# A change to a kernel

A Trainium2 kernel in raw Bass. Each change is traced through the code before it is run; then its result is given, and at the end why.

## The inputs

The reference program's inputs, by name, type and shape:

~~~text
x: float32 [64, 64, 1024]
cond_512: float32 [64, 128]
L0_cond_weights: float32 [4, 64, 64, 3]
L0_cond_biases: float32 [4, 64]
L0_cond_mod_w: float32 [4, 64, 128]
L0_cond_mod_b: float32 [4, 64]
L0_attn_Lambda_ri: float32 [64, 2]
L0_attn_p_ri: float32 [64, 2]
L0_attn_q_ri: float32 [64, 2]
L0_attn_Vc_ri: float32 [64, 64, 2]
L0_attn_Ct_ri: float32 [1, 64, 2]
L0_attn_Bp: float32 [64, 1]
L0_attn_D: float32 [1]
L0_attn_log_step: float32 [1]
L0_cond2_weights: float32 [4, 64, 64, 3]
L0_cond2_biases: float32 [4, 64]
L0_cond2_mod_w: float32 [4, 64, 128]
L0_cond2_mod_b: float32 [4, 64]
L0_ffn_W_base: float32 [1024, 1024]
L0_ffn_b_base: float32 [1024]
L0_ffn_W_router: float32 [8, 1024]
L0_ffn_A: float32 [8, 16, 1024]
L0_ffn_B: float32 [8, 1024, 16]
~~~

## The kernel

This version passes the check below. Parts that the changes do not touch are left out, as marked.

~~~python
import itertools
from contextlib import ExitStack
import numpy as np
import concourse.bass as bass
from concourse import mybir
F32 = mybir.dt.float32
FR = mybir.dt.float32r
I32 = mybir.dt.int32
U32 = mybir.dt.uint32
ALU = mybir.AluOpType
ACT = mybir.ActivationFunctionType
AX = mybir.AxisListType
B, C, L = 64, 64, 1024
# ... lines 14 to 16 left out
TILES = B // 2
# ... lines 18 to 22 left out
H = L // 2
Q = L // 4
EVEN = Q + 2
WCOLS = L + ER + E
# ... lines 27 to 36 left out
NCM = 2 * KW
EB = 32
APW = 516
T_IN, T_S1, T_B1, T_S3, T_B2, T_S2, T_B3, T_S4, T_BETA, T_BETA4, T_C0, T_C1, NTAB = range(13)
GATE = 10
# ... lines 42 to 47 stand in the diff
ALL = slice(0, P)
def constants():
    k = np.arange(L)
    om = np.exp(-2j * np.pi * k / L)
    om[L // 2] = -1.0
# ... lines 53 to 58 left out
    tw = np.exp(2j * np.pi * np.outer(k2, k1) / L)
    outer = np.exp(2j * np.pi * np.outer(k1, k1) / 8) / L
# ... lines 61 to 116 left out
def build(nc, d, out):
    with ExitStack() as ctx:
        def sb(name, shape, dt=F32, c=ctx):
            return c.enter_context(nc.sbuf_tensor(name, shape, dt))
        def sem(name):
            return ctx.enter_context(nc.semaphore(name))
        sh = Shared()
        sh.psum = [ctx.enter_context(nc.psum_tensor(f"psum{i}", [P, 2, 512], F32)) for i in range(4)]
        sh.kpad = nc.dram_tensor("kpad", [1, PAD + L], F32, kind="Internal").ap()
        sh.x1d = nc.dram_tensor("x1d", [TILES, P, 2, H], F32, kind="Internal").ap()
        sh.ident = sb("ident", [P, P])
        sh.m0f = sb("m0f", [P, 2, 2, P])
        sh.m0_h = sb("m0_h", [P, 2, 2, P], FR)
        sh.m0_l = sb("m0_l", [P, 2, 2, P], FR)
        sh.cm_h = sb("cm_h", [P, 2, NCM, P], FR)
        sh.cm_l = sb("cm_l", [P, 2, NCM, P], FR)
        sh.em1 = sb("em1", [P, 2, 2, P])
        sh.em2 = sb("em2", [P, 2, 2, C])
        sh.em3 = sb("em3", [P, 2, 3, C])
        sh.w3T = sb("w3T", [P, 2, KW, C])
        sh.tabs = sb("tabs", [P, 2, NTAB, B])
        sh.tabp = sb("tabp", [P, 2, 2, TILES])
        sh.vec = sb("vec", [P, 2, 2, NL])
# ... lines 140 to 146 stand in the diff
        sh.xin = sb("xin", [P, 2, H])
        sh.vfix = sb("vfix", [P, 2, B, 2])
        sh.apad_h = sb("apad_h", [P, 2, B, 4], FR)
        sh.apad_l = sb("apad_l", [P, 2, B, 4], FR)
        sh.xg = sb("xg", [P, EB, 8])
        sh.xe = sb("xe", [P, EB, 2, 7])
        sh.apadf = sb("apadf", [P, EB, 4])
        sh.et = sb("et", [P, EB, 2, 6])
        sh.ae = sh.et[:, :, :, 0:5]
        sh.de = sb("de", [P, EB, 2, 9])
        sh.ee = sb("ee", [P, EB, 2, 4])
        sh.xin_in = sem("xin_in")
        sh.edge_pads = sem("edge_pads")
        sh.edge_in = sem("edge_in")
        sh.edge_scaled, sh.edge_laid = sem("edge_scaled"), sem("edge_laid")
        sh.pe_edge = sem("pe_edge")
        sh.edge_a, sh.edge_up, sh.edge_mid = sem("edge_a"), sem("edge_up"), sem("edge_mid")
        sh.edge_first = sem("edge_first")
        sh.edge_step = sem("edge_step")
        sh.edge_steps = 0
        sh.edge_read = {}
        sh.pool_step = sem("pool_step")
        sh.pool_steps = 0
        sh.apad_ready, sh.vfix_ready = sem("apad_ready"), sem("vfix_ready")
# ... lines 171 to 185 left out
def edge_lay(nc, pool, sh, e):
    pool.wait_ge(sh.edge_scaled, e + 1)
    if e:
        pool.wait_ge(sh.pe_edge, 4 * (e - 1) + 1)
    xg = sh.xg[:, :, :].rearrange("p b (s n) -> p b s n", s=2)
    for n, (to, s, k, frm, i) in enumerate(edge_pairs()):
        ins = nc.gpsimd.tensor_copy(sh.xe[to, :, s, k], xg[frm, :, s, i])
# ... lines 193 to 200 left out
    for to, s, k, frm, i in edge_pairs():
        ins = nc.scalar.activation(sh.xe[to, :, s, k], xg[frm, :, s, i], ACT.Copy)
    ins.then_inc(sh.edge_laid, 1)
def edge_pe0(nc, pe, sh, e, bank):
    pe.wait_ge(sh.edge_laid, e + 1)
    for q in range(2):
        ins = nc.tensor.matmul(bank[:, 0:EB * 10], sh.m0f[:, e // 2, q, :], sh.xe[:, :, :, 2 * q:2 * q + 5],
                               start=q == 0, stop=q == 1)
    ins.then_inc(sh.pe_edge, 1)
def edge_pe1(nc, pe, sh, e, bank):
    pe.wait_ge(sh.edge_a, e + 1)
    for q in range(2):
        ins = nc.tensor.matmul(bank[:, 0:EB * 8], sh.em1[:, e // 2, q, :], sh.ae[:, :, :, q:q + 4], start=q == 0, stop=q == 1)
    ins.then_inc(sh.pe_edge, 1)
def edge_pe2(nc, pe, sh, e, bank):
    pe.wait_ge(sh.edge_up, e + 1)
    for q in range(2):
        ins = nc.tensor.matmul(bank[LOW, 0:EB * 12], sh.em2[:, e // 2, q, :],
                               view(flat4(sh.de), q, (18, EB), (11, 2), (1, 6)), start=q == 0, stop=q == 1)
    ins.then_inc(sh.pe_edge, 1)
def edge_pe3(nc, pe, sh, e, bank):
    pe.wait_ge(sh.edge_mid, e + 1)
    for q in range(3):
        ins = nc.tensor.matmul(bank[LOW, 0:EB * 4], sh.em3[:, e // 2, q, :], sh.ee[:, :, :, q:q + 2], start=q == 0, stop=q == 2)
    ins.then_inc(sh.pe_edge, 1)
def edge_link(ve, sh, ins, read=None):
    sh.edge_steps += 1
    if read is not None:
        sh.edge_read[read] = sh.edge_steps
    ins.then_inc(sh.edge_step, 1)
    ve.wait_ge(sh.edge_step, sh.edge_steps)
def edge_tab(sh, e, i, n, rows=ALL):
# ... lines 233 to 242 left out
def edge_ve0(nc, ve, sh, e, bank):
    V, c, g = nc.vector, e // 2, EB * (e % 2)
    ve.wait_ge(sh.pe_edge, 4 * e + 1)
# ... lines 246 to 255 left out
    V.tensor_tensor(sh.apad_l[:, c, g:g + EB, :], sh.apadf[:, :, :], sh.apad_h[:, c, g:g + EB, :].bitcast(F32),
                    ALU.subtract).then_inc(sh.apad_ready, 1)
# ... lines 258 to 260 left out
        for src, odd in ((LOW, 0), (HIGH, 1)):
# ... lines 262 to 265 left out
def edge_ve1(nc, ve, sh, e, bank):
    V = nc.vector
    ve.wait_ge(sh.pe_edge, 4 * e + 2)
# ... lines 269 to 276 left out
    ins = V.tensor_tensor(corner, corner, sh.tabs[:, e // 2, T_C0:T_C0 + 2, g:g + EB].rearrange("p s b -> p b s"), ALU.add)
# ... lines 278 to 282 left out
        for src, odd in ((LOW, 0), (HIGH, 1)):
# ... lines 284 to 286 left out
def edge_ve2(nc, ve, sh, e, bank):
    V = nc.vector
    ve.wait_ge(sh.pe_edge, 4 * e + 3)
# ... lines 290 to 293 left out
        ins = V.tensor_tensor(view(flat4(sh.ee), 1, (8, EB), (3, 2), (1, 3), rows=half), et[:, :, :, odd:6:2],
                              edge_tab(sh, e, T_B3, 3, LOW), ALU.add)
    ins.then_inc(sh.edge_mid, 1)
def edge_ve3(nc, ve, sh, e, bank):
    V, c, g = nc.vector, e // 2, EB * (e % 2)
    ve.wait_ge(sh.pe_edge, 4 * e + 4)
# ... lines 300 to 303 left out
        ins = V.tensor_scalar(sh.vfix[half, c, g:g + EB, :], et[:, :, :, odd], sh.vec[LOW, 1, c, 3:4], None, ALU.add)
    ins.then_inc(sh.vfix_ready, 1)
def program(nc, d, out, sb, sem, sh):
    psum, ident, m0f, m0_h, m0_l, cm_h, cm_l, w3T = sh.psum, sh.ident, sh.m0f, sh.m0_h, sh.m0_l, sh.cm_h, sh.cm_l, sh.w3T
    tabs, tabp, iota8, vec = sh.tabs, sh.tabp, sh.iota8, sh.vec
    bt_h, bt_l, toep_h, toep_l = sh.bt_h, sh.bt_l, sh.toep_h, sh.toep_l
    xin, x1d = sh.xin, sh.x1d
# ... lines 311 to 313 left out
    xs_h = sb("xs_h", [P, 2, H + 2], FR)
    xs_l = sb("xs_l", [P, 2, H + 2], FR)
    a_h = sb("a_h", [P, 2, APW], FR)
    a_l = sb("a_l", [P, 2, APW], FR)
    vbuf = sb("vbuf", [P, 2 * H + 2 * Q])
# ... lines 319 to 329 left out
    as_h = sb("as_h", [P, 2, Q + 1], FR)
    as_l = sb("as_l", [P, 2, Q + 1], FR)
    a_f = sb("a_f", [P, 2, Q])
# ... lines 333 to 424 left out
    xin_in = sh.xin_in
    xr_in, x1r_in, x1_out, out_done = sem("xr_in"), sem("x1r_in"), sem("x1_out"), sem("out_done")
    vm_in, vm_hi, vm_lo = [sem("vm_in0"), sem("vm_in1")], sem("vm_hi"), sem("vm_lo")
    vs_sum, vs_hi, vs_lo = sem("vs_sum"), sem("vs_hi"), sem("vs_lo")
# ... lines 429 to 434 stand in the diff
    pair_done, pair_out, third_done, third_out = sem("pair_done"), sem("pair_out"), sem("third_done"), sem("third_out")
    v3_odd, v3_val, v3_fix, tr_done = sem("v3_odd"), sem("v3_val"), sem("v3_fix"), sem("tr_done")
    in_scaled = sem("in_scaled")
    u_hi, u_lo = sem("u_hi"), sem("u_lo")
# ... lines 439 to 447 left out
    ps_x, ps_y = psum[2], psum[3]
    ps_pair, ps_third = ps_y[:, 0, :], ps_y[:, 1, :]
# ... lines 450 to 455 left out
    def at(g, n=1, i=0):
        return n * g + i + 1
    def here(*tiles_):
        return all(0 <= g <= LAST for g in tiles_)
    def place(g):
        return g // TILES, g % TILES
    def one(t):
        return slice(t, t + 1)
    def batch(t, b):
        return slice(2 * t + b, 2 * t + b + 1)
# ... lines 466 to 472 left out
    def turn_is(i, *which):
        return i in which
# ... lines 475 to 480 left out
    def group(g):
        return g // (TILES // 2) if g % (TILES // 2) == 0 else None
# ... lines 483 to 488 left out
    def fold(buf, sums):
        slots, tasks = iter(range(8)), []
        for to, half, terms in sums:
            spare = [buf[half, P * n:P * n + P].rearrange("p (c o) -> p c o", c=2) for n in itertools.islice(slots, len(terms) - 1)]
            tasks.append((to, [(w, f, at_) for (w, f), at_ in zip(terms, [to] + spare)]))
        return tasks
    def fold1():
        return fold(xr[:, :, :].rearrange("p q n -> p (q n)"),
                    [(sh.em1[hs, :, q, HALF[p]], hs,
                      [(w1[hs, :, k, :], UP[2 * o + 1 - p + k]) for k in range(KW) if 0 <= 2 * o + 1 - p + k < 4])
                     for hs, q, o in ((LOW, 0, 0), (HIGH, 0, -1), (LOW, 1, 1)) for p in range(2)])
    def fold3():
        return fold(xo[:, :],
                    [(sh.em3[HALF[i % 2], :, i // 2, :], HALF[i % 2],
# ... lines 503 to 508 stand in the diff
        return here(g) and place(g)[0] == 0
    def second(g):
        return here(g) and place(g)[0] == 1
    def chunk(i):
        return 0 <= i - CHUNK_TURN < CHUNKS
    with nc.Block() as block:
        @block.sync
        def _(sp):
            def loads():
# ... lines 518 to 522 left out
                sp.dma_start(xin[:, :, :], d["x_ph"][0]).then_inc(xin_in, 16)
                sp.dma_start(xgA[:, :, :].rearrange("p a b -> p (a b)"), d["x_ends"]).then_inc(ends_in, 16)
                sp.dma_start(m0f[:, :, :, :].rearrange("p a b c -> p (a b c)"), d["m0"]).then_inc(m0_in, 16)
# ... lines 526 to 539 left out
            def body(i):
# ... lines 541 to 559 left out
                if here(i + 2) and not turn_is(i, -2):
                    s, t = place(i + 2)
                    sp.wait_ge(in_lo, at(i + 1))
                    src = d["x_ph"] if s == 0 else x1d
                    sp.dma_start(xin[:, :, :], src[one(t), :, :, :].rearrange("t p b n -> (t p) b n")).then_inc(xin_in, 16)
# ... lines 565 to 569 left out
                if second(i - 1):
                    _, t = place(i - 1)
                    if t == 0:
                        sp.wait_ge(x1_out, 32 * TILES)
# ... lines 574 to 599 left out
                if turn_is(i, TILES):
                    sp.wait_ge(s_lo, TILES)
                    sp.dma_start(xo[:, :], d["ffn_B"]).then_inc(bt_in, 16)
                if second(i - 1):
# ... lines 604 to 608 left out
                    sp.dma_start(xo[:, :], d["b_base"].broadcast_to([P, L])).then_inc(bbase_in, 16)
# ... lines 610 to 612 left out
            def ends(g):
                sp.wait_ge(x1_out, 32 * (TILES // 2 if g == 0 else TILES))
                sp.wait_ge(sh.edge_laid, 2 + g)
                for s in range(2):
                    for b in range(2):
                        src = x1d[16 * g:16 * g + 16, :, b, (H - 4) * s:(H - 4) * s + 4].rearrange("t p n -> p t n")
                        sp.dma_start(sh.xg[:, b:EB:2, 4 * s:4 * s + 4], src).then_inc(sh.edge_in, 16)
            iterations(sp, body)
            sp.wait_ge(out_done, 16 * (TILES - 1) + 16 * len(sums))
        @block.gpsimd
        def _(pool):
            G = nc.gpsimd
            G.memset(zero[:, :], 0.0).then_inc(zero_set, 1)
# ... lines 626 to 628 left out
            G.memset(flat4(sh.em1), 0.0).then_inc(sh.edge_pads, 1)
# ... lines 630 to 637 left out
            def squares(c):
                pool.wait_ge(wT1_in if c else wT_in, 16)
                w = wT[:, c, :, :, :].rearrange("p l k o -> p (l k o)")
                G.tensor_tensor(wsq[:, c, :, :, :].rearrange("p l k o -> p (l k o)"), w, w, ALU.mult).then_inc(wsq_step, 1)
                pool.wait_ge(wsq_step, 2 * c + 1)
                G.tensor_tensor(wsq[:, c, :, 0, :], wsq[:, c, :, 0, :], wsq[:, c, :, 1, :], ALU.add).then_inc(wsq_step, 1)
# ... lines 644 to 668 left out
            G.tensor_tensor(m0_l[:, :, :, :], m0f[:, :, :, :], m0_h[:, :, :, :].bitcast(F32), ALU.subtract).then_inc(mats_lo, 1)
            def folded(n, tasks):
                pool.wait_ge(em_first, n)
                pool.wait_ge(in_lo, 1)
# ... lines 673 to 680 left out
            def combined(g):
                pool.wait_ge(pair_out, at(g, 2, 1))
                pool.wait_ge(third_out, at(g, 2, 1))
                G.tensor_tensor(v3[:, :, 1:H:2], v3[:, :, 1:H:2], by_odd, ALU.subtract).then_inc(v3_odd, 1)
                pool.wait_ge(v3_odd, at(g, 2, 0))
                G.tensor_tensor(v3[:, :, 1:H - 1:2], v3[:, :, 1:H - 1:2], v3[:, :, 2:H:2], ALU.subtract).then_inc(v3_odd, 1)
                pool.wait_ge(v3_odd, at(g, 2, 1))
                G.tensor_tensor(v3[:, :, 0:H:2], v3[:, :, 0:H:2], by_odd, ALU.add).then_inc(v3_val, 1)
            def sum_low(g):
                pool.wait_ge(s_hi, at(g))
                G.tensor_tensor(s_l[:, :, :].rearrange("m j (b c) -> m j b c", b=2), s_sum,
                                s_h[:, :, :].rearrange("m j (b c) -> m j b c", b=2).bitcast(F32), ALU.subtract).then_inc(s_lo, 1)
            def pair_sums(g):
                pool.wait_ge(vm_lo, at(g, 2, 1))
                G.tensor_tensor(vs_f, vm_f[:, :, :, 0, :], vm_f[:, :, :, 1, :], ALU.add).then_inc(vs_sum, 1)
            def pair_sums_low(g):
                pool.wait_ge(vs_hi, at(g))
                if g:
# ... lines 699 to 709 stand in the diff
                if here(i):
                    pair_sums_low(i)
                if first(i - 1):
# ... lines 713 to 718 stand in the diff
                    pool.wait_ge(x1r_in, 32 * (t + 1))
                    G.tensor_tensor(xo[:, :].rearrange("p (n q) -> p n q", q=2), xr[:, :, :].rearrange("p q n -> p n q"),
                                    xo[:, :].rearrange("p (n q) -> p n q", q=2), ALU.add).then_inc(xo_ready, 1)
                for e in edges(i, 2):
                    edge_lay(nc, pool, sh, e)
                if turn_is(i, 3):
                    squares(1)
                if turn_is(i, 4):
                    mats_low(1)
                if turn_is(i, 5):
                    tap_sums(1)
                if turn_is(i, -1):
                    folded(1, fold1())
                    folded(2, fold3())
                    inputs(1)
# ... lines 734 to 743 stand in the diff
        def _(act):
            A = nc.scalar.activation
            def loads():
                act.dma_start(wT[:, 0, :, :, :].rearrange("p l k o -> p (l k o)"), d["w_t"][:, 0:NL * KW * C]).then_inc(wT_in, 16)
# ... lines 748 to 756 left out
            def roots_of(c):
                act.wait_ge(var_ready, c + 1)
                A(dema[:, c, :, :], demt[:, c, :, :], ACT.Sqrt).then_inc(root_ready, 1)
            def mats_high(c):
                act.wait_ge(cm1_in if c else cm_in, 16)
                A(cm_h[:, c, :, :], cmf[:, c, :, :], ACT.Copy).then_inc(mats_hi, 1)
# ... lines 763 to 767 left out
            def rate_times_roots():
                act.wait_ge(rate_ready, 1)
                act.wait_ge(roots_in, 16)
                A(den, roots[:, 0:2, :], ACT.Copy, scale=stp[:, 4:5]).then_inc(rate_out, 1)
            def toeplitz():
                act.wait_ge(pe_toep, 1)
                act.wait_ge(kcol_pad, 1)
                A(kcol[:, 1:L + 1].rearrange("p (a b) -> p a b", a=2), ps_toep, ACT.Copy).then_inc(kcol_ready, 1)
# ... lines 776 to 779 left out
                A(toep_h[:, 0, :], kcol[:, 1:L + 1:2], ACT.Copy).then_inc(toep_hi, 1)
            def toeplitz_differences():
                act.wait_ge(tdif_ready, 1)
                A(toep_h[:, 1:3, :], tdif[:, :, :], ACT.Copy).then_inc(toep_hi, 1)
# ... lines 784 to 789 left out
            A(m0_h[:, :, :, :], m0f[:, :, :, :], ACT.Copy).then_inc(mats_hi, 1)
# ... lines 791 to 796 left out
            def tab(c, t, b, i):
                return tabs[:, c, i, batch(t, b)]
            def scaled3(g):
                c, t = place(g)
# ... lines 801 to 803 left out
                A(x3_h[:, :], w3T[:, c, :, :].rearrange("p k o -> p (k o)"), ACT.Copy, scale=tabp[:, c, 0, one(t)])\
                    .then_inc(x3_hi, 1)
            def composed1(g):
                c, t = place(g)
                act.wait_ge(step1_done, at(g))
                A(c1_h[:, :], ps_step[:, 0:5 * C], ACT.Copy, scale=tabp[:, c, 1, one(t)]).then_inc(c1_hi, 1)
            def composed2(g):
                for b in range(2):
                    act.wait_ge(vm_in[b], 32 * (g + 1))
                    if g:
                        act.wait_ge(pair_done, at(g - 1, 2, b))
# ... lines 815 to 820 stand in the diff
                A(vs_h[:, :, :, :], vs_f, ACT.Copy).then_inc(vs_hi, 1)
            def inputs(g):
                c, t = place(g)
                act.wait_ge(xin_in, 16 * (g + 1))
                for b in range(2):
                    ins = A(xin[:, b, :], xin[:, b, :], ACT.Copy, scale=tab(c, t, b, T_IN))
# ... lines 827 to 833 stand in the diff
                    act.wait_ge(l0_done, at(g, 2, b))
                    if b == 0 and g:
                        act.wait_ge(as_lo, at(g - 1))
                    if b == 0 and group(g) is not None:
                        act.wait_ge(sh.apad_ready, group(g) + 1)
                    A(a_f[:, b, 0:1], sh.apad_h[:, c, batch(t, b), 1].bitcast(F32), ACT.Identity,
                      bias=sh.apad_l[:, c, batch(t, b), 1].bitcast(F32))
                    A(a_f[:, b, 1:Q], ps_x[:, b, 2:H:2], ACT.Copy, scale=tab(c, t, b, T_S1)).then_inc(a_odd, 1)
                    A(by_parity(a_h, b), ps_x[:, b, :].rearrange("p (m r) -> p r m", r=2), ACT.Copy, scale=tab(c, t, b, T_S1))\
                        .then_inc(a_hi, 1)
            def pads(g):
                c, t = place(g)
                act.wait_ge(a_hi, at(g, 2, 1))
                act.wait_ge(a_lo, at(g, 2, 1))
                for to, pad in ((a_h, sh.apad_h), (a_l, sh.apad_l)):
                    whole = to[:, :, :].rearrange("p b n -> p (b n)")
                    ins = A(view(whole, 0, (APW, 2), (Q + 1, 2), (1, 2)),
                            pad[:, c, batches(t), :].rearrange("p b (s n) -> p b s n", s=2).bitcast(F32), ACT.Copy)
                ins.then_inc(a_pad, 1)
            def row_ends(g):
                c, t = place(g)
                act.wait_ge(v3_val, at(g))
                if group(g) is not None:
                    act.wait_ge(sh.vfix_ready, group(g) + 1)
                A(v3[:, :, 0:H:H - 1], sh.vfix[:, c, batches(t), :], ACT.Copy).then_inc(v3_fix, 1)
# ... lines 859 to 864 stand in the diff
                  scale=tab(c, t, b, T_S4), bias=tab(c, t, b, T_BETA)).then_inc(pair_out, 1)
            def third_evacuated(g):
                c, t = place(g)
                act.wait_ge(third_done, at(g, 2, 1))
                for b in range(2):
                    A(v3[:, b, 1:H:2], ps_third[:, Q * b:Q * b + Q], ACT.Identity, scale=tab(c, t, b, T_S4),
                      bias=tab(c, t, b, T_BETA4)).then_inc(third_out, 1)
            def turned(g):
                act.wait_ge(tr_done, at(g))
                if by_blocks(g):
                    act.wait_ge(pe_out, place(g)[1])
                A(u_h[:, :, :, :].rearrange("m k b c -> m b k c"), ps_x[:, :, :].rearrange("m b (k c) -> m b k c", c=C), ACT.Copy)\
                    .then_inc(u_hi, 1)
            def odd_times(g):
                A(s_odd.rearrange("m j b c -> m b j c"),
                  ps_x[:, :, :].rearrange("m b (j q c) -> m b j q c", q=2, c=C)[:, :, 0:3, 0, :], ACT.Copy).then_inc(odd_out, 1)
            def first_turns():
# ... lines 882 to 887 left out
                A(tmp, den, ACT.Square).then_inc(sq_ready, 1)
# ... lines 889 to 910 left out
            def body(i):
# ... lines 912 to 921 left out
                if here(i):
                    pair_evacuated(i, 0)
                if here(i + 2):
                    scaled3(i + 2)
                if first(i - 1):
                    act.wait_ge(sum_ready, at(i - 1))
                    A(s_h[:, :, :].rearrange("m j (b c) -> m j b c", b=2), s_sum, ACT.Copy).then_inc(s_hi, 1)
                if turn_is(i, 1):
                    toeplitz_differences()
                if here(i):
                    pair_evacuated(i, 1)
                    third_evacuated(i)
                if turn_is(i, TILES + 1):
# ... lines 935 to 947 stand in the diff
                if second(i - 1):
                    _, t = place(i - 1)
# ... lines 950 to 957 stand in the diff
                    act.wait_ge(wst_in, 16 * (n + 1))
# ... lines 959 to 964 stand in the diff
                    roots_of(1)
            first_turns()
            for i in range(1, 66):
                body(i)
        @block.vector
        def _(ve):
# ... lines 971 to 1017 left out
            def through(c, l):
                ve.wait_ge(pe_beta, 3 * c + l + 1)
                x_, ps = xmid[:, c, :], ps_beta[c][:, B * l:B * l + B]
                scale, shift = ((T_S2, T_B2), (T_S3, T_B3), (T_S4, None))[l]
                link(V.tensor_tensor(x_, ps, tabs[:, c, scale, :], ALU.mult))
                beta_read[c, l] = steps[0]
                if l < 2:
                    V.tensor_tensor(x_, x_, tabs[:, c, shift, :], ALU.add).then_inc(beta_ready, 1)
                else:
                    link(V.tensor_tensor(x_, x_, vec[:, 1, c, 3:4].to_broadcast([P, B]), ALU.add))
                    V.tensor_scalar(tabs[:, c, T_BETA, :], x_, 0.5, None, ALU.mult)
                    V.tensor_scalar(tabs[:, c, T_BETA4, :], x_, 2.0, None, ALU.mult).then_inc(beta_tab, 1)
# ... lines 1030 to 1035 left out
            def state_vectors():
# ... lines 1037 to 1043 left out
                for xr_, xim, re, im, nim in XS:
                    V.scalar_tensor_tensor(out=re, in0=yv[:, :, 1], scalar=xim, in1=re, op0=ALU.mult, op1=ALU.add)
                    last = V.scalar_tensor_tensor(out=nim, in0=yv[:, :, 0], scalar=xim, in1=im, op0=ALU.mult,
# ... lines 1047 to 1103 left out
            def transfer():
# ... lines 1105 to 1121 left out
                for c in range(2):
                    last = V.tensor_tensor(Y[10 + c], F[0][c], Y[8 + c], ALU.subtract)
# ... lines 1124 to 1141 left out
            def toeplitz():
                ve.wait_ge(kcol_ready, 1)
                V.tensor_tensor(tdif[:, 0, :], kcol[:, 0:L:2], kcol[:, 1:L + 1:2], ALU.subtract)
                V.tensor_tensor(tdif[:, 1, :], kcol[:, 2:L + 2:2], kcol[:, 1:L + 1:2], ALU.subtract).then_inc(tdif_ready, 1)
# ... lines 1146 to 1150 left out
                V.tensor_tensor(toep_l[:, 0, :], kcol[:, 1:L + 1:2], toep_h[:, 0, :].bitcast(F32), ALU.subtract).then_inc(toep_lo, 1)
            def toeplitz_differences():
                ve.wait_ge(tdif_ready, 1)
                ve.wait_ge(toep_hi, 2)
                V.tensor_tensor(toep_l[:, 1:3, :], tdif[:, :, :], toep_h[:, 1:3, :].bitcast(F32), ALU.subtract).then_inc(toep_lo, 1)
            def scaled3(g):
                c, t = place(g)
                ve.wait_ge(x3_hi, at(g))
                V.scalar_tensor_tensor(out=x3_l[:, :], in0=w3T[:, c, :, :].rearrange("p k o -> p (k o)"),
                                       scalar=tabp[:, c, 0, one(t)], in1=x3_h[:, :].bitcast(F32),
                                       op0=ALU.mult, op1=ALU.subtract).then_inc(x3_lo, 1)
            def composed1(g):
                c, t = place(g)
                ve.wait_ge(c1_hi, at(g))
                V.scalar_tensor_tensor(out=c1_l[:, :], in0=ps_step[:, 0:5 * C], scalar=tabp[:, c, 1, one(t)],
                                       in1=c1_h[:, :].bitcast(F32), op0=ALU.mult, op1=ALU.subtract).then_inc(c1_lo, 1)
# ... lines 1167 to 1177 left out
            def taps(g, n0, n1):
                src = ps_step[:, 0:7 * C].rearrange("p (k c) -> p k c", c=C)
                todo = ((0, 0, 6), (6, 2, 6), (2, 0, 6), (1, 1, 5), (4, 0, 6), (3, 1, 5), (6, 0, 0), (5, 1, 5))
                for n, (j, k0, k1) in list(enumerate(todo))[n0:n1]:
                    to = vv[:, (k0 + j) // 2:(k1 + j) // 2 + 1, :]
                    if n < 2:
                        V.tensor_scalar(to, src[:, k0:k1 + 1:2, :], BOTH[j], None, ALU.mult).then_inc(blur, 1)
# ... lines 1185 to 1188 left out
            def composed2(g):
                for b in range(2):
                    ve.wait_ge(vm_hi, at(g, 2, b))
                    V.tensor_tensor(vm_l[:, b, :], vm_ff[:, b, :], vm_h[:, b, :].bitcast(F32), ALU.subtract).then_inc(vm_lo, 1)
            def layer0(g):
                c, t = place(g)
                for b in range(2):
                    ve.wait_ge(a_hi, at(g, 2, b))
                    V.scalar_tensor_tensor(out=by_parity(a_l, b), in0=ps_x[:, b, :].rearrange("p (m r) -> p r m", r=2),
                                           scalar=tabs[:, c, T_S1, batch(t, b)], in1=by_parity(a_h, b).bitcast(F32),
                                           op0=ALU.mult, op1=ALU.subtract).then_inc(a_lo, 1)
                ve.wait_ge(a_odd, at(g, 2, 1))
                for b in range(2):
                    ins = V.scalar_tensor_tensor(out=a_f[:, b, :], in0=ps_x[:, b, 1:H:2],
# ... lines 1203 to 1208 stand in the diff
                    ve.wait_ge(odd_out, at(g))
                V.tensor_tensor(u_l[:, :, :, :].rearrange("m k b c -> m b k c"),
                                ps_x[:, :, :].rearrange("m b (k c) -> m b k c", c=C),
                                u_h[:, :, :, :].rearrange("m k b c -> m b k c").bitcast(F32), ALU.subtract).then_inc(u_lo, 1)
# ... lines 1213 to 1220 stand in the diff
                                      v3[frm, :, :].rearrange("p b (k n) -> p b k n", n=P)[:, :, :, to])
                if n1 == 16:
                    ins.then_inc(tr_done, 1)
            def even_and_odd(g):
                V.tensor_tensor(s_sum.rearrange("m j b c -> m b j c"),
                                ps_x[:, :, :].rearrange("m b (j q c) -> m b j q c", q=2, c=C)[:, :, 0:3, 1, :],
                                s_odd.rearrange("m j b c -> m b j c"), ALU.add).then_inc(sum_ready, 1)
            def residual(g):
                ve.wait_ge(xr_in, 16 * (g + 1))
                ve.wait_ge(s4_tail, at(g))
                V.tensor_tensor(xr[:, :, 3 * P:H], ps_tail.rearrange("p (q n) -> p q n", q=2), xr[:, :, 3 * P:H], ALU.add)\
# ... lines 1232 to 1234 left out
                V.tensor_tensor(xr[:, :, :], ps_p.unsqueeze(1).to_broadcast([P, 2, H]), xr[:, :, :], ALU.add)\
# ... lines 1236 to 1249 left out
            def router_end(k):
                g = GATE * k
                V.tensor_tensor(gate[:, 0:1], top[:, 1:2], top[:, 0:1], ALU.subtract).then_inc(gate_step, 1)
# ... lines 1253 to 1271 left out
            def lora(k):
# ... lines 1273 to 1275 left out
                V.tensor_tensor(hwT_l, ps_hwT, hwT_h.bitcast(F32), ALU.subtract).then_inc(hwT_lo, 1)
# ... lines 1277 to 1355 left out
            def body(i):
# ... lines 1357 to 1362 left out
                if here(i + 1):
                    blurs(i + 1)
                if here(i + 2):
                    scaled3(i + 2)
                if turn_is(i, 1):
                    toeplitz_differences()
                if chunk(i - 1):
                    n = i - 1 - CHUNK_TURN
                    o = slice(n * CHUNK, (n + 1) * CHUNK)
                    ve.wait_ge(w_hi, n + 1)
                    V.tensor_tensor(wt_l[:, o], wst[:, :], wt_h[:, o].bitcast(F32), ALU.subtract).then_inc(w_lo, 1)
                if turn_is(i, TILES + 1):
                    ve.wait_ge(bt_hi, 1)
                    V.scalar_tensor_tensor(out=bt_l, in0=xo[:, :], scalar=LORA, in1=bt_h.bitcast(F32),
# ... lines 1377 to 1383 stand in the diff
                if by_blocks(i):
                    turn(i, 0, 4)
                if second(i - 1):
                    router_begin(place(i - 1)[1])
                if by_blocks(i):
# ... lines 1389 to 1394 stand in the diff
                    residual(i - 1)
                if here(i + 2):
                    composed1(i + 2)
                if second(i - 1):
                    lora(place(i - 1)[1])
                if by_blocks(i):
                    turn(i, 10, 16)
                if second(i - 1):
                    output(place(i - 1)[1])
# ... lines 1404 to 1407 left out
        def _(pe):
            def product(to, parts, first_, last):
                ins = None
                for n, (stat_h, stat_l, mov_h, mov_l) in enumerate(parts):
                    end = last and n == len(parts) - 1
                    nc.tensor.matmul(to, stat_h, mov_h, start=first_ and n == 0, stop=False, skip_group_check=True)
                    nc.tensor.matmul(to, stat_h, mov_l, start=False, stop=False, skip_group_check=True)
                    ins = nc.tensor.matmul(to, stat_l, mov_h, start=False, stop=end, skip_group_check=True)
                return ins
# ... lines 1417 to 1428 left out
            def constant(c, l):
                pe.wait_ge(wsum_step, 2 * c + 2)
                pe.wait_ge(beta_ready, 3 * c + l + 1)
                nc.tensor.matmul(ps_beta[c][:, B * l:B * l + B], wsum[:, l, c, :, :].rearrange("p a b -> p (a b)"),
                                 xmid[LOW, c, :] if l else tabs[LOW, c, T_B1, :], start=True, stop=True).then_inc(pe_beta, 1)
# ... lines 1434 to 1456 left out
            styles(0)
            demod(0)
            def layer0(g):
                c, _ = place(g)
# ... lines 1461 to 1466 stand in the diff
            def step1(g):
                c, _ = place(g)
                if g in (0, TILES):
                    pe.wait_ge(mats_lo, 1 if g == 0 else 3)
                pe.wait_ge(x3_lo, at(g))
                for k in range(KW):
                    ins = product(ps_step[:, C * k:C * (k + KW)], [(cm_h[:, c, k, :], cm_l[:, c, k, :], x3_h[:, :], x3_l[:, :])],
                                  k == 0, k == KW - 1)
                ins.then_inc(step1_done, 1)
            def step2(g):
                c, _ = place(g)
                pe.wait_ge(c1_lo, at(g))
                for k in (2, 1, 0):
                    ins = product(ps_step[:, C * (2 - k):C * (7 - k)],
                                  [(cm_h[:, c, KW + k, :], cm_l[:, c, KW + k, :], c1_h[:, :], c1_l[:, :])], k == 2, k == 0)
                ins.then_inc(step2_done, 1)
            def pair(g, b):
                if b == 0:
                    pe.wait_ge(a_pad, at(g))
                else:
                    pe.wait_ge(pair_out, at(g, 2, 0))
# ... lines 1488 to 1494 left out
            def third(g, b):
                if b == 0:
                    pe.wait_ge(as_lo, at(g))
# ... lines 1498 to 1508 left out
            def s4(g, i):
                pe.wait_ge(pair_out, at(g + 1, 2, 1))
# ... lines 1511 to 1558 left out
            def first_turns():
# ... lines 1560 to 1586 left out
                pe.wait_ge(a_lo, at(1, 2, 1))
                pe.wait_ge(as_sum, at(1))
                turn(0)
            def body(i):
# ... lines 1591 to 1600 left out
                for k, stage in enumerate((edge_pe0, edge_pe1, edge_pe2, edge_pe3)):
                    for e in edges(i, 3 + k):
                        if i - 2 < TILES:
                            pe.wait_ge(x1_ready, i - 1)
                        else:
                            pe.wait_ge(out_ready, i - 1 - TILES)
# ... lines 1607 to 1628 left out
                if second(i - 1):
# ... lines 1630 to 1634 left out
                    if t == 0:
                        pe.wait_ge(x1_ready, TILES)
                        pe.wait_ge(w_lo, CHUNKS)
                    elif not turn_is(i - 1, LAST):
                        pe.wait_ge(out_ready, t)
                    (ffn_by_parts(i - 1) if turn_is(i - 1, LAST) else ffn(0)).then_inc(pe_gate, 1)
                    if turn_is(i - 1, LAST):
                        pe.wait_ge(out_part, 3)
                    ffn(1)
                if here(i + 2):
                    if here(i + 1):
                        pe.wait_ge(blur, at(i + 1, NBLUR, NBLUR - 1))
                    step1(i + 2)
                if second(i - 1):
                    _, t = place(i - 1)
                    if by_blocks(i):
                        edges_read(i)
                        ffn(2, range(KT // 2))
# ... lines 1653 to 1658 stand in the diff
                        pe.wait_ge(hwT_lo, t + 1)
                        lora(0).then_inc(pe_out, 1)
                        lora(1).then_inc(pe_out, 1)
                        ffn(2, range(KT // 2, KT))
                        lora(2).then_inc(pe_out, 1)
                    elif turn_is(i - 1, LAST - 1):
# ... lines 1665 to 1669 left out
                    else:
                        ffn(2, range(KT // 2, KT))
                        pe.wait_ge(hwT_lo, t + 1)
                        if turn_is(i, TILES + 1):
# ... lines 1674 to 1677 left out
                if here(i) and not by_blocks(i):
                    if here(i + 1):
                        pe.wait_ge(a_lo, at(i + 1, 2, 1))
                        pe.wait_ge(as_sum, at(i + 1))
# ... lines 1682 to 1707 left out
~~~

## The check

Each version is built for the chip and then run in the instruction-level simulator with its race detector on. The run must end, and the outputs must be finite and agree with the reference within bounds. A version can fail by a data race, a semaphore race, a deadlock, NaN or inf, wrong values, a read of memory that it has not written, or a refusal by the build. The simulator fills memory that was never written with NaN and refuses most reads of bytes that still belong to an earlier tile.

## Change 1, to the kernel above

~~~diff
--- before.py
+++ after.py
@@ -42,6 +42,7 @@
 EDGE_TURN = {1: 5, 2: 25, 3: 36}
 STYLE_TURN = 15
 CHUNK_TURN = 3
+THREE = TILES + 3
 NBLUR = 8
 LOW, HIGH = slice(0, C), slice(C, P)
 HALF = (LOW, HIGH)
@@ -140,7 +141,7 @@
         lag = sb("lag", [P, 2, 3, H], FR)
         sh.toep_h, sh.toep_l = lag[:, 0, :, :], lag[:, 1, :, :]
         flat = lag[:, :, :, :].rearrange("p a b n -> p (a b n)")
-        sh.bt_h, sh.bt_l = flat[:, 0:L], flat[:, L:2 * L]
+        sh.bt_h, sh.bt_l, sh.bt_end = flat[:, 0:L], flat[:, L:2 * L], flat[:, 2 * L:3 * L]
         sh.tail_h = sb("tail_h", [P, 2, 2, P], FR)
         sh.tail_l = sb("tail_l", [P, 2, 2, P], FR)
         sh.iota8 = sb("iota8", [P, E])
@@ -429,6 +430,8 @@
     wst_in, w_hi, w_lo = sem("wst_in"), sem("w_hi"), sem("w_lo")
     in_hi, in_lo = sem("in_hi"), sem("in_lo")
     l0_done, a_hi, a_lo, a_pad = sem("l0_done"), sem("a_hi"), sem("a_lo"), sem("a_pad")
+    in_diff, ms_sum, ms_hi, ms_lo, shared_out, y_out = (sem("in_diff"), sem("ms_sum"), sem("ms_hi"),
+                                                                 sem("ms_lo"), sem("shared_out"), sem("y_out"))
     a_odd, as_sum, as_hi, as_lo = sem("a_odd"), sem("as_sum"), sem("as_hi"), sem("as_lo")
     x3_hi, x3_lo, step1_done, c1_hi, c1_lo = sem("x3_hi"), sem("x3_lo"), sem("step1_done"), sem("c1_hi"), sem("c1_lo")
     step2_done, blur = sem("step2_done"), sem("blur")
@@ -503,6 +506,18 @@
                       [(w3T[HALF[i % 2], :, k, :], DOWN[i - k]) for k in range(KW) if 0 <= i - k < 4]) for i in range(6)])
     def edges(i, stage):
         return [e for e, t in EDGE_TURN.items() if i == t + stage]
+    def three(g):
+        return here(g) and g >= THREE
+    def since(g, n=1, i=0):
+        return at(g - THREE, n, i)
+    xp_h, xp_l = (t[:, :, :].rearrange("p b n -> p (b n)")[:, 0:L] for t in (xs_h, xs_l))
+    lag_end = sh.bt_end
+    d0_h, d0_l = lag_end[:, 0:H], lag_end[:, H:L]
+    d0 = vbuf[:, 2 * H:].rearrange("p (b m) -> p b m", b=2)
+    old = tabs[:, 0, :, :].rearrange("p i b -> p (i b)")
+    a_even = old[:, 0:H].rearrange("p (b m) -> p b m", b=2)
+    sums_of = (old[:, H:H + Q], sh.em1[:, 0, :, :].rearrange("p q n -> p (q n)"))
+    msum, ms_h, ms_l = m0f[:, 0, 0, :], m0_h[:, 0, 0, :], m0_l[:, 0, 0, :]
     def by_blocks(g):
         return here(g) and TILES < g < LAST
     def first(g):
@@ -699,11 +714,40 @@
                     pool.wait_ge(third_done, at(g - 1, 2, 1))
                 G.tensor_tensor(vs_l[:, :, :, :], vs_f, vs_h[:, :, :, :].bitcast(F32), ALU.subtract)\
                     .then_inc(vs_lo, 1)
+            def matrix_sum():
+                pool.wait_ge(sh.pe_edge, 5)
+                G.tensor_tensor(msum, m0f[:, 1, 0, :], m0f[:, 1, 1, :], ALU.add).then_inc(ms_sum, 1)
+            def matrix_sum_low():
+                pool.wait_ge(ms_hi, 1)
+                G.tensor_tensor(ms_l, msum, ms_h.bitcast(F32), ALU.subtract).then_inc(ms_lo, 1)
+            def differences(g):
+                pool.wait_ge(in_scaled, at(g))
+                pool.wait_ge(v3_val, at(g - 2))
+                G.tensor_scalar(d0[:, :, 0:1], xin[:, :, 0:1], -1.0, None, ALU.mult)
+                G.tensor_tensor(d0[:, :, 1:Q], xin[:, :, 1:H - 1:2], xin[:, :, 2:H:2], ALU.subtract).then_inc(in_diff, 1)
+                pool.wait_ge(in_diff, since(g, 2, 0))
+                G.tensor_tensor(xin[:, :, 1:H:2], xin[:, :, 1:H:2], xin[:, :, 0:H:2], ALU.subtract).then_inc(in_diff, 1)
+            def neighbours(g):
+                pool.wait_ge(y_out, since(g, 2, 1))
+                for b in range(2):
+                    ins = G.tensor_tensor(sums_of[b], a_f[:, b, :], a_even[:, b, :], ALU.add)
+                ins.then_inc(as_sum, 1)
             def inputs(g):
                 pool.wait_ge(in_hi, at(g))
+                if three(g):
+                    G.tensor_tensor(xp_l.rearrange("p (r b m) -> p b m r", r=2, b=2), xin[:, :, :].rearrange("p b (m r) -> p b m r", r=2),
+                                    xp_h.rearrange("p (r b m) -> p b m r", r=2, b=2).bitcast(F32), ALU.subtract)
+                    G.tensor_tensor(d0_l.rearrange("p (b m) -> p b m", b=2), d0, d0_h.rearrange("p (b m) -> p b m", b=2).bitcast(F32),
+                                    ALU.subtract).then_inc(in_lo, 1)
+                    return
                 G.tensor_tensor(xs_l[:, :, 1:H + 1], xin[:, :, :], xs_h[:, :, 1:H + 1].bitcast(F32), ALU.subtract).then_inc(in_lo, 1)
             def column_sums_low(g):
                 pool.wait_ge(as_hi, at(g))
+                if three(g):
+                    for b in range(2):
+                        ins = G.tensor_tensor(as_l[:, b, 0:Q], sums_of[b], as_h[:, b, 0:Q].bitcast(F32), ALU.subtract)
+                    ins.then_inc(as_lo, 1)
+                    return
                 G.tensor_tensor(as_l[:, :, 0:Q], a_f[:, :, :], as_h[:, :, 0:Q].bitcast(F32), ALU.subtract)\
                     .then_inc(as_lo, 1)
             def body(i):
@@ -713,6 +757,16 @@
                     sum_low(i - 1)
                 if here(i):
                     combined(i)
+                if three(i + 1):
+                    neighbours(i + 1)
+                if three(i + 2):
+                    differences(i + 2)
+                if three(i + 1):
+                    column_sums_low(i + 1)
+                if turn_is(i, TILES):
+                    matrix_sum()
+                if turn_is(i, TILES + 1):
+                    matrix_sum_low()
                 if second(i - 1):
                     _, t = place(i - 1)
                     pool.wait_ge(bbase_in, 16 * (t + 1))
@@ -734,10 +788,13 @@
                     column_sums_low(0)
                     pair_sums(0)
                 else:
+                    if three(i + 2):
+                        inputs(i + 2)
                     if here(i + 1):
                         pair_sums(i + 1)
+                    if here(i + 1) and not three(i + 1):
                         column_sums_low(i + 1)
-                    if here(i + 2):
+                    if here(i + 2) and not three(i + 2):
                         inputs(i + 2)
             iterations(pool, body)
         @block.scalar
@@ -815,6 +872,11 @@
                     A(vm_h[:, b, :], vm_ff[:, b, :], ACT.Copy).then_inc(vm_hi, 1)
             def column_sums(g):
                 act.wait_ge(as_sum, at(g))
+                if three(g):
+                    for b in range(2):
+                        ins = A(as_h[:, b, 0:Q], sums_of[b], ACT.Copy)
+                    ins.then_inc(as_hi, 1)
+                    return
                 A(as_h[:, :, 0:Q], a_f[:, :, :], ACT.Copy).then_inc(as_hi, 1)
             def pair_sums(g):
                 act.wait_ge(vs_sum, at(g))
@@ -827,7 +889,29 @@
                 ins.then_inc(in_scaled, 1)
             def inputs_high(g):
                 act.wait_ge(in_scaled, at(g))
+                if three(g):
+                    act.wait_ge(in_diff, since(g, 2, 1))
+                    A(xp_h.rearrange("p (r b m) -> p b m r", r=2, b=2), xin[:, :, :].rearrange("p b (m r) -> p b m r", r=2), ACT.Copy)
+                    A(d0_h.rearrange("p (b m) -> p b m", b=2), d0, ACT.Copy).then_inc(in_hi, 1)
+                    return
                 A(xs_h[:, :, 1:H + 1], xin[:, :, :], ACT.Copy).then_inc(in_hi, 1)
+            def odd_product(g):
+                c, t = place(g)
+                act.wait_ge(as_lo, at(g - 1))
+                act.wait_ge(a_lo, at(g - 1, 2, 1))
+                if group(g) is not None:
+                    act.wait_ge(sh.apad_ready, group(g) + 1)
+                for b in range(2):
+                    A(a_f[:, b, 0:1], sh.apad_h[:, c, batch(t, b), 1].bitcast(F32), ACT.Identity,
+                      bias=sh.apad_l[:, c, batch(t, b), 1].bitcast(F32))
+                act.wait_ge(l0_done, at(g, 2, 1))
+                for b in range(2):
+                    ins = A(a_even[:, b, :], ps_pair[:, Q * b:Q * b + Q], ACT.Copy, scale=tab(c, t, b, T_S1))
+                ins.then_inc(shared_out, 1)
+            def halves_high(g):
+                for r, (src, o) in enumerate(((a_f[:, :, :], 1), (a_even, EVEN + 1))):
+                    act.wait_ge(y_out, since(g, 2, r))
+                    A(a_h[:, :, o:o + Q], src, ACT.Copy).then_inc(a_hi, 1)
             def layer0(g):
                 c, t = place(g)
                 for b in range(2):
@@ -859,6 +943,8 @@
             def pair_evacuated(g, b):
                 c, t = place(g)
                 act.wait_ge(pair_done, at(g, 2, b))
+                if three(g + 1):
+                    act.wait_ge(in_lo, at(g + 1))
                 if b == 0 and t == 0:
                     act.wait_ge(beta_tab, c + 1)
                 A(view(vbuf, H * b, (2 * H + b - H * b, 2), (2, Q)), ps_pair.rearrange("p (r m) -> p r m", r=2), ACT.Identity,
@@ -935,13 +1021,20 @@
                     act.wait_ge(s4_done, TILES)
                     act.wait_ge(bt_in, 16)
                     A(bt_h, xo[:, :], ACT.Copy, scale=LORA).then_inc(bt_hi, 1)
-                if here(i + 1):
+                if three(i + 1):
+                    odd_product(i + 1)
+                elif here(i + 1):
                     layer0(i + 1)
+                if three(i + 2):
+                    inputs(i + 2)
+                if three(i + 1):
+                    halves_high(i + 1)
                 if by_blocks(i):
                     row_ends(i)
                 if here(i + 1):
                     composed2(i + 1)
                     column_sums(i + 1)
+                if here(i + 1) and not three(i + 1):
                     pads(i + 1)
                 if here(i) and not by_blocks(i):
                     row_ends(i)
@@ -950,8 +1043,13 @@
                     act.wait_ge(gate_step, GATE * t + 4)
                     A(gate[:, 1:2], gate[:, 0:1], ACT.Exp).then_inc(act_exp, 1)
                 if here(i + 2):
-                    inputs(i + 2)
+                    if not three(i + 2):
+                        inputs(i + 2)
                     inputs_high(i + 2)
+                if turn_is(i, TILES):
+                    act.wait_ge(ms_sum, 1)
+                    act.wait_ge(l0_done, at(TILES - 1, 2, 1))
+                    A(ms_h, msum, ACT.Copy).then_inc(ms_hi, 1)
                 if chunk(i):
                     n = i - CHUNK_TURN
                     o = slice(n * CHUNK, (n + 1) * CHUNK)
@@ -959,6 +1057,8 @@
                     A(wt_h[:, o], wst[:, :], ACT.Copy).then_inc(w_hi, 1)
                 if here(i + 2):
                     composed1(i + 2)
+                if three(i + 1):
+                    pads(i + 1)
                 if turn_is(i, 2):
                     mats_high(1)
                 if style(i, -1):
@@ -1203,6 +1303,22 @@
                                                  scalar=tabs[:, c, T_S1, batch(t, b)], in1=a_f[:, b, :],
                                                  op0=ALU.mult, op1=ALU.add)
                 ins.then_inc(as_sum, 1)
+            def halves(g):
+                c, t = place(g)
+                ve.wait_ge(shared_out, since(g))
+                ve.wait_ge(as_lo, at(g - 1))
+                for r, (to, o) in enumerate(((a_f, 1), (a_even, 0))):
+                    if r:
+                        ve.wait_ge(y_out, since(g, 2, 0))
+                    for b in range(2):
+                        ins = V.scalar_tensor_tensor(out=to[:, b, o:Q], in0=ps_x[:, r, Q * b + o:Q * b + Q],
+                                                     scalar=tabs[:, c, T_S1, batch(t, b)], in1=a_even[:, b, o:Q],
+                                                     op0=ALU.mult, op1=ALU.add)
+                    ins.then_inc(y_out, 1)
+            def halves_low(g):
+                for r, (src, o) in enumerate(((a_f[:, :, :], 1), (a_even, EVEN + 1))):
+                    ve.wait_ge(a_hi, at(g, 2, r))
+                    V.tensor_tensor(a_l[:, :, o:o + Q], src, a_h[:, :, o:o + Q].bitcast(F32), ALU.subtract).then_inc(a_lo, 1)
             def turned(g):
                 ve.wait_ge(u_hi, at(g))
                 if first(g):
@@ -1213,8 +1329,11 @@
             def turn(g, n0, n1):
                 if n0 == 0:
                     ve.wait_ge(v3_fix, at(g))
-                    ve.wait_ge(a_lo, at(g + 1, 2, 1))
-                    ve.wait_ge(as_sum, at(g + 1))
+                    if three(g + 1):
+                        ve.wait_ge(y_out, since(g + 1, 2, 1))
+                    else:
+                        ve.wait_ge(a_lo, at(g + 1, 2, 1))
+                        ve.wait_ge(as_sum, at(g + 1))
                 for n in range(n0, n1):
                     frm, to = slice(32 * (n % 4), 32 * (n % 4) + 32), slice(32 * (n // 4), 32 * (n // 4) + 32)
                     ins = V.transpose(ps_x[to, :, :].rearrange("p b (k n) -> p b k n", n=P)[:, :, :, frm],
@@ -1377,7 +1496,9 @@
                                            op0=ALU.mult, op1=ALU.subtract).then_inc(bt_lo, 1)
                 if second(i - 1):
                     inserted(i)
-                if here(i + 1):
+                if three(i + 1):
+                    halves(i + 1)
+                elif here(i + 1):
                     layer0(i + 1)
                 if not second(i - 1):
                     inserted(i)
@@ -1389,6 +1510,8 @@
                     turn(i, 4, 10)
                 if second(i - 1):
                     router_end(place(i - 1)[1])
+                if three(i + 1):
+                    halves_low(i + 1)
                 if here(i + 1):
                     composed2(i + 1)
                 if first(i - 1):
@@ -1461,6 +1584,15 @@
                 if g == 0:
                     pe.wait_ge(mats_lo, 2)
                 pe.wait_ge(in_lo, at(g))
+                if three(g):
+                    product(ps_x[:, 0, :], [(m0_h[:, c, 0, :], m0_l[:, c, 0, :], d0_h, d0_l)], True, True)
+                    product(ps_x[:, 1, :], [(m0_h[:, c, 1, :], m0_l[:, c, 1, :], xp_h[:, H:L], xp_l[:, H:L])], True, True)\
+                        .then_inc(l0_done, 1)
+                    if g == THREE:
+                        pe.wait_ge(ms_lo, 1)
+                    pe.wait_ge(pair_out, at(g - 1, 2, 1))
+                    product(ps_pair, [(ms_h, ms_l, xp_h[:, 0:H], xp_l[:, 0:H])], True, True).then_inc(l0_done, 1)
+                    return
                 for b in range(2):
                     product(ps_x[:, b, :], [(m0_h[:, c, q, :], m0_l[:, c, q, :], xs_h[:, b, q:q + H], xs_l[:, b, q:q + H])
                                             for q in range(2)], True, True).then_inc(l0_done, 1)
@@ -1653,6 +1785,8 @@
                     pe.wait_ge(hw_ready, t + 1)
                     if here(i):
                         pe.wait_ge(pair_out, at(i, 2, 1))
+                    if three(i + 1):
+                        pe.wait_ge(shared_out, since(i + 1))
                     nc.tensor.transpose(ps_hwT, hw[:, :], ident[:, :]).then_inc(pe_hwT, 1)
                     if turn_is(i - 1, LAST):
                         ffn(2, range(KT // 2))
~~~

### Trace

1. Hunks in order.
- `THREE = 35`.
- `sh.bt_end`: words 2048..3071 of `lag`.
- Six semaphores: `in_diff, ms_sum, ms_hi, ms_lo, shared_out, y_out`.
- Aliases: `xp_h/xp_l` on `xs_h/xs_l`; `d0_h/d0_l` on `bt_end`; `d0` on `vbuf[:, 2H:]`; `a_even` and `sums_of` on `tabs[:,0]` and `em1[:,0]`; `msum, ms_h, ms_l` on the c=0, q=0 slices of `m0f, m0_h, m0_l`.
- Pool: `matrix_sum(_low)`, `differences`, `neighbours`, branches in `inputs` and `column_sums_low`, body order.
- ACT: branches in `column_sums` and `inputs_high`; `odd_product`, `halves_high`; an `in_lo` wait in `pair_evacuated`; the `ms_h` copy; `pads` moved later.
- DVE: `halves`, `halves_low`, waits in `turn`.
- PE: `layer0` with three products (two to `ps_x`, one to `ps_pair`); a `shared_out` wait before `ps_hwT`.

2. Arithmetic. The old product is y[n] = M0·x[n-1] + M1·x[n], from `xs_h[:, b, q:q+H]` with the data at column 1. The new shared term is S[m] = (M0+M1)·x[2m]. `d0[0] = -x[0]` and `d0[m] = x[2m-1]-x[2m]`: both `1:H-1:2` and `2:H:2` count 255. The odd half becomes x[2m+1]-x[2m]. So S + M0·d0 = y[2m] and S + M1·diff = y[2m+1]. `matrix_sum` uses `m0f[:, 1, ...]`, the c=1 layer, right for g≥35. The algebra is right.

3. Layout. `xp_h` as `(r b m)` puts evens at 0..511 and differences at 512..1023; PE takes `[0:H]` for S and `[H:L]` for M1. `halves` reads `ps_x[:, r, Q*b+o:Q*b+Q]`, the same b-major order. Even results go to `a_h` columns 1..256, odd ones to 259..514. `pads` writes columns 0, 1, 257, 258, where 1 is y[0] (`apad` index 1), the value also placed in `a_f[:, b, 0:1]`. `by_parity` is left out, but the pad positions and `EVEN = 258` agree with this. Sums are `a_f + a_even`, even plus odd, as before.

4. Sizes. `tabs[:,0]` holds 12·64 = 768 words, `a_even` 512 plus `sums_of[0]` 256: exact. `em1[:,0]` holds 256. `vbuf` tail 512. `lag` is 2·3·512 = 3072, so `[2L:3L]` fits. No new SBUF tensor.

5. Are the borrowed bytes free? `tabs[:,0]` serves c=0: tiles 0..31 and edges 0, 1. The first write is `odd_product(35)` in body 34, after `l0_done` for tile 35. `em1[:,0]` is read by `edge_pe1` for e<2, turn 5+4 at the latest. `lag`: ACT already waited `s4_done, TILES` in body 33 before writing `bt_h`, and writes `d0_h` later in that body; `d0_l` follows `in_hi`. `m0f[:,0]`: Pool waits `pe_edge` 5 = 4·1+1, the stage 0 of e=1. `ms_h` waits `l0_done` 64, so PE is done with c=0; `ms_l` follows `ms_hi`. PE waits `ms_lo` 1, which covers both. Unprinted readers of these slices cannot be excluded; no printed one is left.

6. Does `d0` clash with `by_odd`? `pair_evacuated` writes the tail at 2H+2m+b, and `combined(i)` reads it until `v3_val`. `differences(i+2)` waits `v3_val, at(g - 2)`, i.e. tile i. The next tail write is `pair_evacuated(i+1)`, which waits `in_lo` for i+2: at g=34 that is 36, after Pool read `d0` and after ACT read it (`in_hi`). Closed both ways.

7. `xin`. SP reloads after `in_lo` of the previous tile. ACT scales, `in_scaled`; Pool forms `d0`, waits its own `in_diff`, then rewrites the odd columns; ACT waits `since(g,2,1)` (2 at g=35, 58 at g=63); Pool subtracts after `in_hi`. The Trainium skill says consecutive Pool instructions are no barrier between cores; here each partition stays on its core, and the overwrite has a wait besides.

8. `xp` and `d0_h` overwritten while PE reads? `inputs_high(g+1)` follows `odd_product(g)`, which waits `l0_done, at(g, 2, 1)`, signalled by the last product; matmuls complete in order. For g=35 the old `layer0(34)` waits both b on ACT. Closed.

9. `ps_pair`. PE waits `pair_out, at(g - 1, 2, 1)` before S. `pair(g,0)` waits `a_pad`, which ACT raises after reading S. `ps_hwT` now waits `shared_out, since(i + 1)`; the first is i=34, value 1. That the line is needed suggests `ps_hwT` shares the bank; its placement is left out. S, hwT and pair are therefore sequenced. `halves` takes one PSUM input (`ps_x`) and one SBUF input, legal. Pool gets no PSUM operand.

10. `a_f`, `a_even` and sums. `odd_product(g)` waits `as_lo(g-1)` and `a_lo(g-1)`, so Pool and DVE have finished reading. DVE waits `shared_out`; the ACT writes precede it in order. `a_even` is updated in place with identical patterns; the even half goes first and `y_out` is waited. `halves_high` waits `y_out`, hence column 0 is covered too. `neighbours(g+1)` overwrites `sums_of` after `y_out(g+1)`, which follows ACT's `column_sums(g)` and, through `as_lo(g)`, Pool's reads. Closed.

11. Counts. `a_hi`, `a_lo`, `l0_done`: two per tile as before. `in_hi`, `in_lo`, `as_hi`, `as_lo`: one. `as_sum` moves from DVE to Pool: can Pool's 36th increment satisfy the wait for 35? `neighbours(35)` needs `y_out` 2, issued by DVE after `layer0(34)`, and `shared_out`, issued by ACT after `column_sums(34)`. The remaining PE wait on `as_sum` is for `not by_blocks(i)`, latest tile 33. No mixing.

12. Deadlock, body 40. ACT: pair and third evacuated, `odd_product(41)`, `inputs(42)`, `halves_high(41)`, `row_ends(40)`, `column_sums(41)`, gate Exp, `inputs_high(42)`, composed1, `pads(41)`. Pool: `combined(40)` → `neighbours(41)` → `differences(42)` → `column_sums_low(41)` → `inputs(42)`. DVE: `halves(41)`, turn, router, `halves_low(41)`. ACT needs `halves_low` only at `pads`, after Exp; Pool needs `as_hi`, which ACT gives before it needs `in_diff`; `row_ends` needs `v3_val`, before `neighbours`. No cycle.

13. Body 33, first use: ACT does `layer0(34)`, `inputs(35)`, `column_sums(34)`, `pads(34)`, `inputs_high(35)`; Pool does `differences(35)`, `inputs(35)`, then `column_sums_low(34)`. ACT's `column_sums(34)` needs DVE's `as_sum`, not Pool. Closed. Body 62 builds tile 63; `three(64)` is false, so no wait hangs on tile 64.

14. PE's place for `layer0(i+1)` in body i is left out. Its new wait needs `pair(i,1)` issued earlier on PE. ACT evacuates pair and third before taking `l0_done`, which fits that order but does not prove it. This is the main open point.

15. Does `turn` overwrite unread `ps_x`? It waits `y_out` second of g+1, after all `halves` reads; ACT no longer reads `ps_x` for that tile. `a_odd` is waited only in the old DVE branch.

16. Nothing printed fails. The riskiest new access is `d0` in the tail of `vbuf`, closed by `act.wait_ge(in_lo, at(g + 1))` and `pool.wait_ge(v3_val, at(g - 2))`. The remaining risk is the hidden PE order and hidden readers of reused slices. The forecast is a pass.

Verdict before the run: it passes the check (chance of passing: 76 in 100).

### Result

The version passed the check. It also gave the right result on a Trainium2 chip.

## Why change 1 passed

A near version failed with a data race:

~~~text
RaceCondition: Single-core race (core 0)
WRITE(tabs) without proper synchronization with prior op READ(tabs) which is DVE instruction #1023, but this WRITE is only synchronized with DVE instructions through #1020.
Prior Instruction I-7962 : DVE TensorScalarPtr wait:S[as_lo]>=35 out=[dt.float32@a_f_set+1:[[512, 128], [1, 255]]] in=[dt.float32@psum2_set+1:[[1024, 128], [1, 255]], dt.float32@tabs_set+838:[[1536, 128], [1, 1]], dt.float32@tabs_set+1:[[1536, 128], [1, 255]]] op0=AluOpType.mult reverse0=False op1=AluOpType.add reverse1=False apply_transpose=False is_tensor_scalar_addr=False is_scalar_tensor_tensor=True is_tensor_tensor_scan=False negate_second_output=False 
[cut]
~~~

From that version to this one:

~~~diff
--- before.py
+++ after.py
@@ -1309,4 +1309,6 @@
                 ve.wait_ge(as_lo, at(g - 1))
                 for r, (to, o) in enumerate(((a_f, 1), (a_even, 0))):
+                    if r:
+                        ve.wait_ge(y_out, since(g, 2, 0))
                     for b in range(2):
                         ins = V.scalar_tensor_tensor(out=to[:, b, o:Q], in0=ps_x[:, r, Q * b + o:Q * b + Q],
~~~

Most exposed is `halves`, since `a_even` is both source and destination. For r = 0 it is `in1=a_even[:, b, o:Q]` with output `a_f`; for r = 1 the output is `a_even` itself, in `tabs`. The r = 1 writes overwrite bytes the r = 0 instructions read. `if r: ve.wait_ge(y_out, since(g, 2, 0))` holds them until the r = 0 pair has signalled; that wait is 1 at g = 35.

The near version lacks it. Its message names the reader, I-7962: output `a_f_set+1`, inputs `psum2_set+1` and `tabs_set+1`, 255 words, with `S[as_lo]>=35`. That is r = 0, b = 0 at g = 35. The scalar at `tabs_set+838` agrees: 768 + 64·1 + 6, where `T_S1` is 1 and `batch(3, 0)` starts at 6. The writer's line is cut. The repair adds only a wait in front of r = 1, and of that pair b = 0 writes the words that I-7962 read.

The deciding rule comes from the message and the repair together: on VectorE a write must be synchronized with an earlier instruction's read of the same bytes, even on the same engine, and program order did not count. The Trainium skill's measured hazard there is read after write on VectorE. The near version on a chip: not run.

The trace in hindsight. Step 10 decided it: "`a_even` is updated in place" and "the even half goes first and `y_out` is waited". It cites the right wait but does not spell out that the wait separates r = 0's read of `a_even` from r = 1's write, and step 16 ranks the `vbuf` tail as riskier. Step 9 rested on the left-out placement of `ps_hwT`, step 14 on the left-out place of PE's `layer0`, and steps 5 and 16 on hidden readers of reused slices. The pass settles these for the simulator, and the chip run gave the right result.

To carry over. When a change makes a buffer serve first as input and then as in-place output of consecutive instructions on one engine, check for a completion wait between the read and the overwrite; this checker does not accept VectorE program order for it.
